# Attention step loops unrolled on the Scalar and Vector engines, weighing done per pair of head steps, and a deeper ring of score-weight buffers

A Trainium2 kernel in raw Bass, reviewed for correctness before it was run.

## The reference

~~~python
import numpy as np
import jax
import jax.numpy as jnp
def _softmax(x, axis=-1):
    return jax.nn.softmax(x, axis=axis)
def _gelu(x):
    return jax.nn.gelu(x, approximate=True)
def _silu(x):
    return jax.nn.silu(x)
def _sigmoid(x):
    return jax.nn.sigmoid(x)
def _layernorm(x, axis=-1, eps=1e-05):
    m = jnp.mean(x, axis=axis, keepdims=True)
    v = jnp.var(x, axis=axis, keepdims=True)
    return (x - m) / jnp.sqrt(v + eps)
def _scatter_add(tgt, idx, src, axis=0):
    return tgt.at[idx].add(src)
def _segment_sum(src, seg, n):
    return jax.ops.segment_sum(src, seg, n)
kernel_name = 'mk_macaron_d1_jaxref_r8_beb9ea'
def setup_inputs(seed: int=0):
    np.random.seed(seed)
    _w = jnp.asarray
    def _L0_attn_setup():
        import jax, jax.numpy as jnp
        import numpy as np
        D_MODEL = 128
        N_HEAD = 16
        HEAD_DIM = D_MODEL // N_HEAD
        EPS = 1e-06
        B, T = (4, 128)
        def _eml(x, agg, eps=EPS):
            return jnp.log(jnp.abs(x) + eps) - jnp.log(agg + eps)
        def _split_heads(t):
            b, s, _ = t.shape
            return t.reshape(b, s, N_HEAD, HEAD_DIM).transpose(0, 2, 1, 3)
        key = jax.random.key(seed)
        k0, k1, k2, k3 = jax.random.split(key, 4)
        x = jax.random.normal(k0, (B, T, D_MODEL), dtype=jnp.float32)
        bound = 0.1 / np.sqrt(D_MODEL)
        w_qkv = jax.random.uniform(k1, (3 * D_MODEL, D_MODEL), jnp.float32, -bound, bound)
        w_ky = jax.random.uniform(k2, (D_MODEL, D_MODEL), jnp.float32, -bound, bound)
        w_proj = jax.random.uniform(k3, (D_MODEL, D_MODEL), jnp.float32, -bound, bound)
        return {'x': x, 'w_qkv': w_qkv, 'w_ky': w_ky, 'w_proj': w_proj}
    _L0_attn_in = _L0_attn_setup()
    def _L0_ffn_setup():
        import jax, jax.numpy as jnp
        import numpy as np
        S, N, D, F, E = (256, 8, 128, 512, 8)
        STD = 0.02
        key = jax.random.key(seed)
        ks = jax.random.split(key, 5)
        x = jax.random.normal(ks[0], (S, N, D), dtype=jnp.float32)
        Wg = jax.random.normal(ks[1], (E, D), dtype=jnp.float32) * STD
        W1 = jax.random.normal(ks[2], (E, F, D), dtype=jnp.float32) * STD
        b1 = jnp.zeros((E, F), dtype=jnp.float32)
        W2 = jax.random.normal(ks[3], (E, D, F), dtype=jnp.float32) * STD
        b2 = jnp.zeros((E, D), dtype=jnp.float32)
        return {'x': x, 'Wg': Wg, 'W1': W1, 'b1': b1, 'W2': W2, 'b2': b2}
    _L0_ffn_in = _L0_ffn_setup()
    _d = {'L0_attn_x': _L0_attn_in['x'], 'L0_attn_w_qkv': _L0_attn_in['w_qkv'], 'L0_attn_w_ky': _L0_attn_in['w_ky'], 'L0_attn_w_proj': _L0_attn_in['w_proj'], 'L0_ffn_Wg': _L0_ffn_in['Wg'], 'L0_ffn_W1': _L0_ffn_in['W1'], 'L0_ffn_b1': _L0_ffn_in['b1'], 'L0_ffn_W2': _L0_ffn_in['W2'], 'L0_ffn_b2': _L0_ffn_in['b2']}
    _x0 = _d['L0_attn_x']
    _d['L0_attn_x'] = jax.random.normal(jax.random.fold_in(jax.random.key(seed), 1), (4, 512, 128), dtype=_x0.dtype)
    del _x0
    return _d
def reference(L0_attn_x, L0_attn_w_qkv, L0_attn_w_ky, L0_attn_w_proj, L0_ffn_Wg, L0_ffn_W1, L0_ffn_b1, L0_ffn_W2, L0_ffn_b2):
    def _L0_attn_ref(x, w_qkv, w_ky, w_proj):
        import jax, jax.numpy as jnp
        import numpy as np
        D_MODEL = 128
        N_HEAD = 16
        HEAD_DIM = D_MODEL // N_HEAD
        EPS = 1e-06
        B, T = (4, 128)
        def _eml(x, agg, eps=EPS):
            return jnp.log(jnp.abs(x) + eps) - jnp.log(agg + eps)
        def _split_heads(t):
            b, s, _ = t.shape
            return t.reshape(b, s, N_HEAD, HEAD_DIM).transpose(0, 2, 1, 3)
        b, t, _ = x.shape
        qkv = x @ w_qkv.T
        q, k, v = jnp.split(qkv, 3, axis=-1)
        q, k, v = (_split_heads(q), _split_heads(k), _split_heads(v))
        scale = 1.0 / np.sqrt(HEAD_DIM)
        L = jnp.einsum('bhqd,bhkd->bhqk', q, k) * scale
        mask = jnp.tril(jnp.ones((t, t), dtype=L.dtype))[None, None]
        k_y = _split_heads(x @ w_ky.T)
        L_y = jnp.einsum('bhqd,bhkd->bhqk', q, k_y) * scale
        agg = jnp.sum(jnp.exp(jnp.clip(L_y, -15.0, 15.0)) * mask, axis=-1, keepdims=True) + EPS
        r = _eml(L, agg)
        w = jax.nn.softplus(r) * mask
        A = w / (jnp.sum(w, axis=-1, keepdims=True) + EPS)
        out = jnp.einsum('bhqk,bhkd->bhqd', A, v)
        out = out.transpose(0, 2, 1, 3).reshape(b, t, D_MODEL)
        return out @ w_proj.T
    def _L0_ffn_ref(x, Wg, W1, b1, W2, b2):
        import jax, jax.numpy as jnp
        import numpy as np
        S, N, D, F, E = (256, 8, 128, 512, 8)
        STD = 0.02
        scores = jnp.einsum('snd,ed->sne', x, Wg)
        prob = jax.nn.softmax(scores, axis=-1)
        top1_idx = jnp.argmax(prob, axis=-1)
        top1_prob = jnp.take_along_axis(prob, top1_idx[..., None], axis=-1)[..., 0]
        y = jnp.zeros_like(x)
        n_experts = Wg.shape[0]
        for e in range(n_experts):
            h = jax.nn.gelu(jnp.einsum('snd,fd->snf', x, W1[e]) + b1[e], approximate=False)
            ye = jnp.einsum('snf,df->snd', h, W2[e]) + b2[e]
            mask = (top1_idx == e)[..., None]
            y = y + jnp.where(mask, ye * top1_prob[..., None], 0.0)
        return y
    x = L0_attn_x
    x = x + 0.5 * _L0_ffn_ref(_layernorm(x, axis=-1), L0_ffn_Wg, L0_ffn_W1, L0_ffn_b1, L0_ffn_W2, L0_ffn_b2)
    x = x + _L0_attn_ref(_layernorm(x, axis=-1), L0_attn_w_qkv, L0_attn_w_ky, L0_attn_w_proj)
    x = x + 0.5 * _L0_ffn_ref(_layernorm(x, axis=-1), L0_ffn_Wg, L0_ffn_W1, L0_ffn_b1, L0_ffn_W2, L0_ffn_b2)
    return x
_drawn_inputs = setup_inputs
def setup_inputs(seed=0):
    import zlib
    import numpy as np
    out = dict(_drawn_inputs(seed))
    spreads = {'L0_ffn_b1': (0.0, 0.8), 'L0_ffn_b2': (0.0, 0.457)}
    factors = {'L0_attn_w_qkv': 8.0,
     'L0_attn_w_ky': 8.0,
     'L0_attn_w_proj': 8.0,
     'L0_ffn_Wg': 2.965,
     'L0_ffn_W1': 5.925,
     'L0_ffn_W2': 5.367}
    for name, (base, spread) in spreads.items():
        noise = np.random.default_rng([zlib.crc32(name.encode()), seed]).standard_normal(out[name].shape)
        drawn = base * np.exp(spread * noise) if base else spread * noise
        out[name] = jnp.asarray(drawn.astype(out[name].dtype))
    for name, factor in factors.items():
        out[name] = (out[name] * factor).astype(out[name].dtype)
    return out
~~~

## The kernel before

This version passed the check below.

Parts that the change does not touch are left out, as marked.

~~~python
import numpy as np
import concourse.bass as bass
from concourse import mybir
from contextlib import ExitStack, contextmanager
P = 128
NT = 16
NB, TB = 4, 4
SEQ = TB * P
E, F = 8, 512
FC = F // P
W1_W = F + FC
RING = 4
NS = NT + E - 1
H, HD = 16, 8
HP = H // 2
TERMS = 3
Q_TERMS = (0, 0, 1, 1, 0, 2)
K_TERMS = (0, 1, 0, 1, 2, 0)
KROWS = HD * len(Q_TERMS)
EXP_AND_LN = 6
EPS = 1e-6
LN_EPS = 1e-5
SCALE = float(1.0 / np.sqrt(HD))
CLIP = 15.0 / SCALE
MASKED = -3.0e4
STEPS = NB * HP
LAG = HP + 4
SEG_J = ((0,), (3, 1), (2,))
SEG_N = (512, 512, 256)
SEG_MASK = (128, 0, 128)
QUAD = 32
PJ_BANK = (0, 4)
QV_BANK = (2, 6)
WEIGH_TILES = ((0,), (1,), (2, 3))
AO_BANK, AO_K, AO_COL = 5, 5, 256
J_OFF = {0: 0, 3: 512, 1: 640, 2: 1024}
HEAD_W = 1280
STACK_DMAS = 16 * 2 * len(Q_TERMS)
GROUPS = -(-NS // 4)
A_AT = HP - 1
R_AT = A_AT + 1
Q_AT = R_AT + 1
C_AT = LAG + HP - 1
V_AT = C_AT + 1
N_AT = LAG + HP + 1
T_AT = N_AT + 1
P_AT = T_AT + 1
X_AT = P_AT + 1
TAIL = STEPS - LAG
TAIL_BANKS = (0, 1, 2, 4, 0, 5)
END_STEP = (NB - 1) * HP + X_AT + 2
LN_PARTS = ((0, 0, 4), (1, 0, 2), (1, 2, 4), (2, 0, 3), (2, 3, 4))
LN_EARLY = (NB - 1) * HP + X_AT - 1
def late(b):
    return int((b + 1) * HP > TAIL)
def leaving(v):
    e = v - 3 if v < TAIL + 3 else v - 4
    return e if e % 2 == 0 and 0 <= e < STEPS and (e < TAIL) == (v < TAIL + 3) else None
def left(v):
    return sum(leaving(u) is not None for u in range(v))
def stretches(stages):
    cuts = {0, 2, 4, 6, 8, LAG, LAG + 2, LAG + 4} | set(range(STEPS, END_STEP + 1, 2))
    for at in stages:
        for b in range(NB):
            s = (b * HP + at) // 2 * 2
            cuts |= {s, s + 2}
    cuts = sorted(c for c in cuts if c <= END_STEP)
    return list(zip(cuts[:-1], cuts[1:]))
@contextmanager
def steps(engine, s0, s1):
    if s1 - s0 == 2:
        yield s0
    else:
        with engine.Fori(s0 // 2, s1 // 2) as m:
            yield m * 2
def build(nc, x_in, wattn_in, wg_in, w1_in, w2_in, b2_in, out):
    f32, bf16, u32, i32 = mybir.dt.float32, mybir.dt.bfloat16, mybir.dt.uint32, mybir.dt.int32
    ALU, ACT, AX = mybir.AluOpType, mybir.ActivationFunctionType, mybir.AxisListType.X
    ds = bass.ds
    ctx = ExitStack()
    with ctx:
        def sb(name, shape, dt=f32):
            return ctx.enter_context(nc.sbuf_tensor(name, shape, dt))
        def sem(name):
            return ctx.enter_context(nc.semaphore(name))
        X = sb("X", [P, NT, P])
        R1 = sb("R1", [P, 8192])
# ... lines 88 to 91 left out
        REM = R1[:, 4096:5120].rearrange("p (r n) -> p r n", r=2)
        WB = R1[:, 0:5120].rearrange("p (r n) -> p r n", r=2)
        QP3 = R1[:, 5120:5888].bitcast(bf16).rearrange("p (t n) -> p t n", t=TERMS)
        AOT = R1[:, 5888:6400]
        AO = R1[:, 6400:6976].rearrange("p (i h c) -> p i h c", i=TB, h=H)
        NUM = R1[:, 6976:7488].rearrange("p (i h c) -> p i h c", i=TB, h=H)
        OT = R1[:, 7488:8000]
        QREM = OT
        stats = R1[:, 8000:8096].rearrange("p (n s) -> p n s", n=NT)
        mv = R1[:, 8096:8128].rearrange("p (n s) -> p n s", n=NT)
        lnt = R1[:, 8128:8192].rearrange("p (k n) -> p k n", k=4)
        R2 = sb("R2", [P, 4608])
        XN1 = R2[:, 0:2048].rearrange("p (n d) -> p n d", n=NT)
        XNT1 = R2[:, 2048:4096]
        R2B = R2[:, :].bitcast(bf16).rearrange("p (r t n) -> p r t n", r=3, t=TERMS)
        R3 = sb("R3", [P, 24576])
        stacks = R3[:, :].bitcast(bf16).rearrange("p (s q n) -> p s q n", s=3, q=HP)
        QS, YS, KS = stacks[:, 0], stacks[:, 1], stacks[:, 2]
        XS = R3[:, 0:NS * P].rearrange("p (s d) -> p s d", s=NS)
        YO = R3[:, 2944:2944 + NS * P].rearrange("p (s d) -> p s d", s=NS)
        YG = R3[:, 20480:22528].rearrange("p (n d) -> p n d", n=NT)
        HT = R3[:, 8960:9984].rearrange("p (r n) -> p r n", r=2)
        BS = R3[0:TERMS, 9984:10496].bitcast(bf16)
        BL = R3[0:E, 12544:12672]
        BR = R3[0:E, 12672:12800]
        BT = R3[0:E, 13824:14016].bitcast(bf16).rearrange("p (t n) -> p t n", t=TERMS)
        XT = R3[:, 14784:15808].rearrange("p (r n) -> p r n", r=2)
# ... lines 119 to 131 left out
        QT = sb("QT", [P, NT, P])
        VF = sb("V", [P, NT * H * (HD + 1) + QUAD])
        V = VF[:, 0:NT * H * (HD + 1)].rearrange("p (n h c) -> p n h c", n=NT, h=H)
        QPS = sb("QPS", [P, 2, HP, SEQ], bf16)
        QB = QPS[:, :, :, :].rearrange("p r q n -> p (r q n)")[:, 0:2 * TERMS * 2 * SEQ]\
# ... lines 137 to 139 left out
        CL = [R2[:, 1536 + a:1536 + a + 2 * n].rearrange("p (r n) -> p r n", r=2)
              for a, n in ((0, P), (2 * P, 2 * P), (6 * P, 3 * P))] + [CL3]
        WA = sb("WA", [P, 5, P])
        WG = sb("WG", [P, E])
# ... lines 144 to 146 left out
        MA = sb("MA", [P, SEQ])
        MB = sb("MB", [P, 5 * P], i32)
# ... lines 149 to 160 left out
        PS = ctx.enter_context(nc.psum_tensor("PS", [P, 8, 512], f32))
        xs_d = nc.dram_tensor("xs_d", (NS * P, P), f32, kind="Internal").ap()
        ys_d = nc.dram_tensor("ys_d", (NS * P, P), f32, kind="Internal").ap()
        bs_d = nc.dram_tensor("bias_terms_d", (TERMS, E * P), bf16, kind="Internal").ap()
# ... lines 165 to 233 left out
        s_vp = sem("v_prefix_scaled")
        s_num = sem("attn_out_ready")
        s_ot = sem("attn_out_transposed")
        s_otc = sem("attn_out_t_copied")
        s_pr = sem("attn_projected")
        s_out = sem("output_stored")
        aggf = agg[:, :, :, :].rearrange("p i par s -> p (i par s)")
        UNITS = ((0, 0), (1, 0), (2, 0), (0, 1), (1, 1), (2, 1))
        WCOL = (0, 2, 3)
        def b_bank(k, alone):
            return TAIL_BANKS[k] if alone else 4 + k % 2
        def weights(v):
            if isinstance(v, int) and v >= TAIL:
                return (R2[:, 0:2 * HEAD_W], WB[:, 0], WB[:, 1])[(v - TAIL) % 3]
            return WB[:, ds(v & 1, 1), :].rearrange("p o n -> p (o n)")
        def av_bank(v):
            return 3 if v >= TAIL and v // 2 % 2 == TAIL // 2 % 2 else 6
        def stack_rows(par, t):
            return slice(64 * par + HD * t, 64 * par + HD * t + HD)
        def half(w):
            return slice(w * 2 * SEQ, (w + 1) * 2 * SEQ)
        def spread(a, axis, n):
            shape = list(a.shape)
            shape[axis] = n
            return a.broadcast_to(shape)
        def ckf(b):
            return ck[:, b % 2, :, :].rearrange("p i h -> p (i h)")
        block = ctx.enter_context(nc.Block())
        def rows_of(terms, term):
            return [t for t in range(len(terms)) if terms[t] == term]
        @block.sync
        def _(sp):
            for b in range(NB):
                sp.dma_start(X[:, b * TB:(b + 1) * TB, :],
                             x_in[b * SEQ:(b + 1) * SEQ, :].rearrange("(n p) d -> p n d", p=P))\
# ... lines 269 to 278 left out
            sp.dma_start(BS, bs_d).then_inc(s_bs, 16)
            def load_w1(r, s, k, first):
                e = sp.value_load(emap[0:1, s:s + 1] if first else emap[0:1, ds(s, 1)],
                                  min_val=0, max_val=E - 1)
# ... lines 283 to 286 left out
            def store_y(r, s):
                sp.wait_ge(s_y, s + (r * NS + 1))
                sp.dma_start(ys_d[ds(s * P, P), :], YO[:, ds(s, 1), :]).then_inc(s_yd, 16)
            def slots(r):
                sp.wait_ge(s_pos, 2 * r + 2)
# ... lines 292 to 322 left out
            for b in range(NB):
                if b >= 2:
                    sp.wait_ge(s_pb, 6 * HP * (b - 1))
                for term, ready in enumerate((s_qhi, s_qmid, s_qlo)):
                    sp.wait_ge(ready, b + 1)
                    for t in rows_of(Q_TERMS, term):
                        for par in range(2):
                            sp.dma_start(QPS[stack_rows(par, t), b % 2, :, :],
                                         QP3[64 * par:64 * par + 64, term, :]).then_inc(s_qps, 16)
            sp.wait_ge(s_pb, 6 * STEPS)
            sp.dma_start(BS, bs_d).then_inc(s_bs, 16)
            sp.wait_ge(s_pr, NB)
            sp.dma_start(W2, w2_in).then_inc(s_w2, 16)
            slots(1)
            for b in range(NB):
                sp.wait_ge(s_xr, NT + NB + TB * (b + 1))
                sp.dma_start(out[b * SEQ:(b + 1) * SEQ, :].rearrange("(n p) d -> p n d", p=P),
                             X[:, b * TB:(b + 1) * TB, :]).then_inc(s_out, 16)
            sp.wait_ge(s_out, 16 * NB)
        @block.gpsimd
        def _(pool):
# ... lines 344 to 352 left out
            ok = dict(allow_small_or_imprecise_dtypes=True)
            pool.iota(em8[:, :], [[1, E]], base=-E, channel_multiplier=0, **ok).then_inc(s_c0, 1)
            pool.iota(j128[:, :], [[P, NT]], base=0, channel_multiplier=0, **ok).then_inc(s_c0, 1)
            pool.iota(lower8[:, :, :], [[1, E], [-1, E]], base=0, channel_multiplier=0, **ok)\
                .then_inc(s_c0, 1)
            pool.iota(slot_no[:, :], [[1, NS]], base=0, channel_multiplier=0, **ok).then_inc(s_c0, 1)
            pool.iota(seen[:, :], [[P, TB]], base=1, channel_multiplier=1, **ok).then_inc(s_c0, 1)
            pool.wait_ge(s_c0, 13)
            pool.affine_select(out=ident[:, :], in_=ident[:, :], compare_op=ALU.not_equal, fill=1.0,
                               base=0, pattern=[[-1, P]], channel_multiplier=1).then_inc(s_c, 1)
            pool.affine_select(out=tri[:, :], in_=tri[:, :], compare_op=ALU.is_ge, fill=0.0,
                               base=0, pattern=[[1, P]], channel_multiplier=-1).then_inc(s_c, 1)
            pool.affine_select(out=utri[:, :], in_=utri[:, :], compare_op=ALU.is_gt, fill=0.0,
                               base=0, pattern=[[1, P]], channel_multiplier=-1).then_inc(s_c, 1)
            pool.affine_select(out=MA[:, SEQ - P:SEQ], in_=MA[:, SEQ - P:SEQ], compare_op=ALU.is_ge,
                               fill=MASKED, base=0, pattern=[[-1, P]], channel_multiplier=1)\
                .then_inc(s_c, 1)
            for at in (0, P):
                pool.affine_select(out=MB[:, at:at + P], in_=MB[:, at:at + P], compare_op=ALU.is_ge,
                                   fill=0, base=0, pattern=[[1, P]], channel_multiplier=-1)\
                    .then_inc(s_c, 1)
            pool.tensor_scalar(lower8[:, :, :], lower8[:, :, :], 0.0, None, ALU.is_gt).then_inc(s_c, 1)
            def scatter(r):
                pool.wait_ge(s_pos, 2 * r + 1)
                if r == 0:
                    pool.wait_ge(s_zd, 16)
                for n in range(NT):
                    pool.indirect_dma_start(xs_d, bass.IndirectOffsetOnAxis(posi[:, n:n + 1], 0),
                                            XN1[:, n, :], None).then_inc(s_sct, 16)
            def gather(r):
                pool.wait_ge(s_yd, 16 * NS * (r + 1))
# ... lines 384 to 401 left out
            def agg_sums(b):
                pool.wait_ge(s_e, 2 * TB * HP * (b + 1))
                a = agg[:, :, :, b * HP:(b + 1) * HP].rearrange("p i par s -> p (i par) s")
                by_pair = [rt[:, k, :].rearrange("p (i s) -> p i s", s=HP) for k in range(2)]
                link(pool.tensor_scalar(by_pair[0], a, 2.0, 5 * EPS, ALU.mult, ALU.add))
                pool.tensor_scalar(by_pair[1], a, 3 * EPS, None, ALU.add).then_inc(s_apre, 1)
            def scale_q(b):
                t4 = rt[:, 1, :]
# ... lines 410 to 416 left out
            def query_part(b):
# ... lines 418 to 424 left out
                link(pool.tensor_tensor(p_, p_, s_, ALU.mult))
                pool.tensor_scalar(ckf(b), p_, 2.0, None, ALU.mult).then_inc(s_ck, 1)
            def key_counts(b):
                pool.wait_ge(s_ck, b + 1)
# ... lines 429 to 432 left out
                link(pool.tensor_tensor(den.rearrange("p (i h) -> p i h", i=TB), ck[:, b % 2, :, :],
                                        seen_h, ALU.mult))
                pool.tensor_scalar(den, den, EPS, None, ALU.add).then_inc(s_dpre, 1)
            def scaled_q_terms(b):
                pool.wait_ge(s_qrem, b + 1)
# ... lines 438 to 442 left out
            def normalise(b):
# ... lines 444 to 449 left out
                pool.tensor_tensor(numf, numf, spread(rt[:, 5, :].rearrange("p (n o) -> p n o", o=1),
                                                      2, HD), ALU.mult).then_inc(s_num, 1)
            for s in range(END_STEP):
                for b in range(NB):
# ... lines 454 to 468 left out
        def _(act):
            def tables(number):
                act.add_instruction(mybir.InstLoadActFuncSet(
                    name=nc.get_next_instruction_name(), act_func_set_id=number,
                    engine=mybir.EngineType.Activation, ins=[], outs=[]))
            def layer_norm(part, xnt):
                k, b0, b1 = LN_PARTS[part]
                act.wait_ge(s_var, part + 1)
                act.activation(lnt[:, 1, b0 * TB:b1 * TB], lnt[:, 0, b0 * TB:b1 * TB], ACT.Sqrt)\
                    .then_inc(s_std, 1)
                for g in range(b0, b1):
                    act.wait_ge(s_tp, NB * k + g + 1)
                    act.activation(xnt[:, g * SEQ:(g + 1) * SEQ], PS[:, g % 2, :], ACT.Copy)\
                        .then_inc(s_xnt, 1)
            def gelu(r, s, k):
                act.wait_ge(s_up, s + (r * NS + 1))
                for c in range(FC):
                    if c == 0 and (not isinstance(s, int) or s >= 2):
                        act.wait_ge(s_dn, s + (r * NS - 1))
                    last = act.activation(HT[:, k % 2, c * P:(c + 1) * P],
                                          PS[:, k % 2, c * P:(c + 1) * P], ACT.Gelu,
                                          bias=W1[:, k, F + c:F + c + 1])
                last.then_inc(s_h, 1)
            def ffn(r):
                act.wait_ge(s_sh, r + 1)
                act.activation(ex, sh, ACT.Exp).then_inc(s_ex, 1)
                for k in range(RING):
                    gelu(r, k, k)
# ... lines 497 to 503 left out
            def first_term(m):
                u, c = m // 2, m % 2
                act.wait_ge(s_pj, m + 1)
                if u == 5:
                    act.wait_ge(s_stk[0], STACK_DMAS)
                act.activation(SP3[u][:, 0, c * SEQ:(c + 1) * SEQ], PS[:, PJ_BANK[m // 6] + c, :],
                               ACT.Copy)\
                    .then_inc(s_hi, 1)
            def second_term(m):
                u, c = m // 2, m % 2
                act.wait_ge(s_rem, m + 1)
                act.activation(SP3[u][:, 1, c * SEQ:(c + 1) * SEQ], REM[:, c, :], ACT.Copy)\
                    .then_inc(s_mid, 1)
            def q_rows(t):
                act.wait_ge(s_qv, t + 1)
                act.activation(QT[:, 2 * t:2 * t + 2, :],
                               PS[:, QV_BANK[t // 4] + t % 2, :]
                               .rearrange("p (n c) -> p n c", n=2)[:, :, 0:P],
                               ACT.Copy).then_inc(s_qc, 1)
            layer_norm(1, XNT2)
            for m in range(7):
# ... lines 525 to 530 left out
            layer_norm(2, XNT2)
            def after(s):
                if s < 6:
                    first_term(6 + s)
                if 1 <= s < 7:
                    second_term(5 + s)
                if s < 4:
                    q_rows(4 + s)
                for b in range(NB):
                    if s == b * HP + T_AT + late(b):
                        act.wait_ge(s_ot, b + 1)
                        act.wait_ge(s_qlo, min(b + 2, NB))
                        act.activation(OT, PS[:, 7, :], ACT.Copy).then_inc(s_otc, 1)
            def first_pass(s, tiles):
                for i in tiles:
                    n = (i + 1) * P
                    act.wait_ge(s_cl, 4 * s + (i + 1))
                    for par in range(2):
                        act.activation(CL[i][:, par, 0:n], CL[i][:, par, 0:n], ACT.Exp,
                                       scale=SCALE,
                                       accum_out=aggf[:, ds(s + (2 * i + par) * STEPS, 1)])\
                            .then_inc(s_e, 1)
            def second_pass(v):
                act.wait_ge(s_abs, 6 * v + 6)
                act.activation(weights(v), weights(v), ACT.Ln, bias=1.0, scale=1.0)\
                    .then_inc(s_ln, 1)
            def av_out(v, tail):
                act.wait_ge(s_av, len(WEIGH_TILES) * (v + 2))
                if tail:
                    act.wait_ge(s_aotp, v // 2)
                act.activation(AOT, PS[:, av_bank(v) if tail else 6, :], ACT.Copy).then_inc(s_aot, 1)
            tables(EXP_AND_LN)
            for s0, s1 in stretches((T_AT,)):
                with steps(act, s0, s1) as base:
                    for odd in range(2):
                        s = base + odd
                        if s0 >= STEPS:
                            if leaving(s - LAG) is not None:
                                av_out(leaving(s - LAG), True)
                        elif odd and s0 >= LAG + 2:
                            av_out(s - LAG - 3, False)
                        if s0 < STEPS:
                            first_pass(s, range(TB))
                        if LAG <= s0 < STEPS + LAG:
                            second_pass(s - LAG)
                        if s1 - s0 == 2:
                            after(s)
            layer_norm(3, XNT1)
            layer_norm(4, XNT1)
            ffn(1)
        @block.vector
        def _(dve):
            done = [0]
            def mark(ins, times=1):
                done[0] += times
                ins.then_inc(s_dve, 1)
            def settle():
                dve.wait_ge(s_dve, done[0])
            def link(ins):
                mark(ins)
                settle()
            def moments(b):
# ... lines 593 to 595 left out
                for n in range(b * TB, (b + 1) * TB):
                    mark(dve.bn_aggr(mv[:, n, :], stats[:, n, :]))
            def layer_norm(part, xn):
                _, b0, b1 = LN_PARTS[part]
                var, std, inv, tmp = (lnt[:, j, b0 * TB:b1 * TB] for j in range(4))
# ... lines 601 to 654 left out
            def slot_out(r, s):
                dve.wait_ge(s_dn, s + (r * NS + 1))
                dve.tensor_copy(YO[:, ds(s, 1), :], PS[:, ds((s & 1) + 6, 1), 0:P]).then_inc(s_y, 1)
            def constants():
                dve.wait_ge(s_b, 16)
# ... lines 660 to 714 left out
            for t in range(4):
                v_rows(t)
            layer_norm(2, XN2)
            def clip_scores(s, i, first):
                n = (i + 1) * P
                dve.wait_ge(s_pa, 4 * s + (i + 1))
                if not first:
                    dve.wait_ge(s_e, 8 * s + (2 * i - 6))
                bank = 2 * (i % 2)
                dve.scalar_tensor_tensor(
                    out=CL[i][:, :, 0:n], in0=PS[:, bank:bank + 2, 0:n], scalar=-CLIP,
                    in1=spread(MA[:, SEQ - n:SEQ].rearrange("p (o n) -> p o n", o=1), 1, 2),
                    op0=ALU.max, op1=ALU.min).then_inc(s_cl, 1)
            def abs_scores(v, k, first, alone):
                par, g = k % 2, k // 2
                n, at = SEG_N[g], par * HEAD_W + 512 * g
                dve.wait_ge(s_pb, 6 * v + (k + 1))
                if alone and v == TAIL and k == 0:
                    dve.wait_ge(s_e, 2 * TB * STEPS)
                    dve.wait_ge(s_stk[2], STACK_DMAS)
                    dve.wait_ge(s_stk[5], STACK_DMAS)
                elif alone and v > TAIL and k in (0, 2):
                    dve.wait_ge(s_av, 3 * (v - 3) + (1 if k == 0 else 3))
                elif k in (0, 2) and not first and not alone:
                    dve.wait_ge(s_av, 3 * v - (5 if k == 0 else 3))
                bank = b_bank(k, alone)
                dve.tensor_tensor(
                    weights(v)[:, at:at + n].bitcast(i32), PS[:, bank, 0:n].bitcast(i32),
                    MB[:, SEG_MASK[g]:SEG_MASK[g] + n], ALU.bitwise_and).then_inc(s_abs, 1)
            def heads_out(v):
                dve.wait_ge(s_aotp, (v >> 1) + 1)
                w = 2 * (HD + 1)
                for par in range(2):
                    at = ((v >> 1) & 3) * w + par * HP * (HD + 1)
                    dve.tensor_copy(
                        AO.rearrange("p i h c -> p i (h c)")[:, :, ds(at, w)],
                        PS[:, AO_BANK, AO_COL:AO_COL + TB * 2 * w].rearrange("p (i r) -> p i r", i=TB)
                        [:, :, par * w:(par + 1) * w]).then_inc(s_ao, 1)
            def v_prefix(b):
                dve.wait_ge(s_cv, b + 1)
                dve.wait_ge(s_ck, b + 1)
                if b:
                    dve.wait_ge(s_ot, b)
                dve.tensor_tensor(NUM.rearrange("p i h c -> p (i h) c"),
                                  PS[:, 7, :].rearrange("p (h c) -> p h c", c=HD),
                                  over_e(ckf(b), HD), ALU.mult).then_inc(s_vp, 1)
            def scaled_q_terms(b):
                dve.wait_ge(s_qt, b + 1)
                if b:
                    dve.wait_ge(s_qps, STACK_DMAS * b)
                dve.tensor_copy(QP3[:, 0, :], PS[:, 7, :]).then_inc(s_qhi, 1)
                dve.wait_ge(s_qhi, b + 1)
                dve.tensor_tensor(QREM, PS[:, 7, :], QP3[:, 0, :], ALU.subtract).then_inc(s_qrem, 1)
            def after(s):
                if 1 <= s < 7:
                    remainder(5 + s)
                if 1 <= s < 5:
                    v_rows(3 + s)
                for b in range(NB):
                    at = s - b * HP
                    if at == R_AT:
                        dve.wait_ge(s_apre, b + 1)
                        dve.reciprocal(rt[:, 0:2, :], rt[:, 0:2, :]).then_inc(s_arec, 1)
                    if at == Q_AT:
                        scaled_q_terms(b)
                    if at == V_AT:
                        v_prefix(b)
                    if at == N_AT + late(b):
                        dve.wait_ge(s_dpre, b + 1)
                        dve.wait_ge(s_ao, HP * (b + 1))
                        den = rt[:, 5, :]
                        link(dve.tensor_tensor(den, den, AO.rearrange("p i h c -> p (i h) c")[:, :, HD],
                                               ALU.add))
                        dve.reciprocal(den, den).then_inc(s_drec, 1)
                    if at == X_AT + late(b):
                        dve.wait_ge(s_pr, b + 1)
                        xb = X[:, b * TB:(b + 1) * TB, :]
                        dve.tensor_tensor(xb, PS[:, 7, :].rearrange("p (n d) -> p n d", n=TB), xb,
                                          ALU.add).then_inc(s_xr, 1)
                        dve.wait_ge(s_xr, NT + b + 1)
                        moments(b)
            dve.wait_ge(s_stk[1], STACK_DMAS)
            for s0, s1 in stretches((R_AT, Q_AT, V_AT, N_AT, X_AT)):
                if s0 == LAG:
                    dve.wait_ge(s_lo, 12)
                with steps(dve, s0, s1) as base:
                    for odd in range(2):
                        s, v = base + odd, base + (odd - LAG)
                        for k in range(6):
                            if s0 < STEPS and k < TB:
                                clip_scores(s, k, s0 == 0 and not odd)
                            if LAG <= s0 < STEPS + LAG:
                                abs_scores(v, k, s0 == LAG, s0 >= STEPS)
                            if k == AO_K and s0 >= STEPS:
                                if leaving(v) is not None:
                                    heads_out(leaving(v))
                            elif k == AO_K and odd and s0 >= LAG + 2:
                                heads_out(v - 3)
                        if s1 - s0 == 2:
                            after(s)
                            if s == LN_EARLY:
                                layer_norm(3, XN1)
            layer_norm(4, XN1)
            ffn(1)
            for b in range(NB):
                residual(1, b)
        @block.tensor
        def _(pe):
            def layer_norm(part, xn):
                k, b0, b1 = LN_PARTS[part]
                for g in range(b0, b1):
                    pe.wait_ge(s_xn, NT * k + TB * (g + 1))
                    if g >= 2:
                        pe.wait_ge(s_xnt, NB * k + g - 1)
                    for j in range(TB):
                        last = pe.transpose(PS[:, g % 2, j * P:(j + 1) * P], xn[:, g * TB + j, :],
                                            ident[:, :])
                    last.then_inc(s_tp, 1)
                    if k != 1 and g:
                        gate(k // 2, g - 1)
                if k != 1 and b1 == NB:
                    gate(k // 2, NB - 1)
            def gate(r, g):
                pe.wait_ge(s_xnt, 2 * NB * r + g + 1)
                for n in range(g * TB, (g + 1) * TB):
                    last = pe.matmul(PS[:, 2, n * E:(n + 1) * E], XNT1[:, n * P:(n + 1) * P], WG[:, :],
# ... lines 841 to 901 left out
            def project(m):
# ... lines 903 to 907 left out
                pe.matmul(PS[:, PJ_BANK[m // 6] + m % 2, :], WA[:, WCOL[which], :], XNT2[:, at:at + SEQ],
                          start=True, stop=True).then_inc(s_pj, 1)
            def q_v_rows(t):
                if t >= 2:
# ... lines 912 to 919 left out
            layer_norm(1, XN2)
            pe.wait_ge(s_xnt, NB + 2)
            for m in range(6):
                project(m)
# ... lines 924 to 927 left out
            layer_norm(2, XN2)
            pe.wait_ge(s_xnt, 2 * NB)
            def scores_a(s, i):
                b, hp, n = s // HP, s % HP, (i + 1) * P
# ... lines 932 to 939 left out
                last.then_inc(s_pa, 1)
            def scores_b(v, k, alone):
                b, hp, par, g = v // HP, v % HP, k % 2, k // 2
                c = 6 * v + k
                if alone:
                    if v == TAIL and k < 3:
                        pe.wait_ge(s_cl, TB * STEPS)
                    else:
                        pe.wait_ge(s_abs, c - (3 if k == 4 else 1 if k == 0 else 5))
                    if k == AO_K and left(v):
                        pe.wait_ge(s_ao, 2 * left(v))
                elif c >= 2:
                    pe.wait_ge(s_abs, c - 1)
                if not alone and k == 1 and v % 2 == 0 and v >= 4:
                    pe.wait_ge(s_ao, v - 2)
                rows = slice(64 * par, 64 * par + KROWS)
                at = 0
                for j in SEG_J[g]:
                    n = SEQ - j * P
                    last = pe.matmul(PS[:, b_bank(k, alone), at:at + n],
                                     KS[rows, hp, (b * TB + j) * P:(b * TB + j + 1) * P],
                                     QPS[rows, b % 2, hp, j * P:SEQ], start=True, stop=True)
                    at += n
                last.then_inc(s_pb, 1)
            def weigh(v, tiles):
                b, hp = v // HP, v % HP
                if tiles[0] == 0:
                    pe.wait_ge(s_ln, v + 1)
                    if v // 2 == TAIL // 2:
                        pe.wait_ge(s_cl, TB * STEPS)
                    elif v >= 2:
                        pe.wait_ge(s_aot, v // 2 - (1 if v >= TAIL else 0))
                for j in tiles:
                    for par in range(2):
                        quad = QUAD * (2 * par + v % 2)
                        at = par * HEAD_W + J_OFF[j]
                        head = ((b * TB + j) * H + par * HP + hp) * (HD + 1)
                        last = pe.matmul(PS[quad:quad + QUAD, av_bank(v), j * P:SEQ],
                                         VF[:, head:head + QUAD],
                                         weights(v)[:, at:at + SEQ - j * P],
                                         start=j == 0, stop=j == TB - 1)
                last.then_inc(s_av, 1)
            def weighed_t(v, step):
                pe.wait_ge(s_aot, v // 2 + 1)
                pe.wait_ge(s_abs, min(6 * step + (0 if step >= TAIL else AO_K - 1), 6 * STEPS))
                if v >= 2:
                    pe.wait_ge(s_ao, v // 2 * 2)
                used = ident[:, :].rearrange("p (q r) -> p q r", r=QUAD)[:, :, 0:HD + 1]
                for i in range(TB):
                    at = AO_COL + i * 4 * (HD + 1)
                    last = pe.matmul(PS[:, AO_BANK, at:at + 4 * (HD + 1)], AOT[:, i * P:(i + 1) * P],
                                     used, start=True, stop=True)
                last.then_inc(s_aotp, 1)
            def v_prefix(b, shift):
                if shift == 0:
                    if b + 1 < NB:
                        pe.wait_ge(s_qrem, b + 2)
                    if b:
# ... lines 998 to 1001 left out
                if shift == TB - 1:
                    last.then_inc(s_cv, 1)
            def after(s):
                if s < 6:
                    project(6 + s)
# ... lines 1007 to 1012 left out
                for b in range(NB):
                    at = s - b * HP
                    if at == Q_AT:
# ... lines 1016 to 1018 left out
                        for i in range(TB):
                            last = pe.transpose(PS[:, 7, i * P:(i + 1) * P], QT[:, b * TB + i, :],
                                                ident[:, :])
                        last.then_inc(s_qt, 1)
                    if at == T_AT + late(b):
                        pe.wait_ge(s_num, b + 1)
# ... lines 1025 to 1036 left out
            for s in range(END_STEP):
                v = s - LAG
                for u, (which, w) in enumerate(UNITS):
                    if (v if which == 2 else s) == w * 2 * HP:
                        pe.wait_ge(s_stk[u], STACK_DMAS)
                if 0 <= v < STEPS and v % HP == 0:
                    pe.wait_ge(s_qps, STACK_DMAS * (v // HP + 1))
                for k in range(6):
                    if s < STEPS and k < TB:
                        scores_a(s, k)
                    if k == AO_K and leaving(v) is not None:
                        weighed_t(leaving(v), v)
                    if 0 <= v < STEPS:
                        scores_b(v, k, s >= STEPS)
                    if k < TB and s % HP == C_AT % HP and 0 <= s - C_AT < STEPS:
                        v_prefix((s - C_AT) // HP, k)
                    if 1 <= v <= STEPS and s < STEPS and k >= 3:
                        weigh(v - 1, WEIGH_TILES[k - 3])
                    if s >= STEPS and k == 2 and v != TAIL + 1 and v - 2 < STEPS:
                        for tiles in WEIGH_TILES:
                            weigh(v - 1 if v == TAIL else v - 2, tiles)
                after(s)
                if s == LN_EARLY:
                    pe.wait_ge(s_cl, TB * STEPS)
                    layer_norm(3, XN1)
            layer_norm(4, XN1)
            ffn(1)
def kernel(L0_attn_x, L0_attn_w_qkv, L0_attn_w_ky, L0_attn_w_proj, L0_ffn_Wg, L0_ffn_W1, L0_ffn_b1,
           L0_ffn_W2, L0_ffn_b2):
    import concourse.bacc as bacc
    from concourse.bass_utils import run_bass_kernel_spmd
    def c(a):
        return np.ascontiguousarray(a)
    wq, wk, wv = np.split(np.asarray(L0_attn_w_qkv), 3, axis=0)
    def by_channel(w):
        return np.transpose(np.asarray(w).reshape(HP, 2, HD, P), (1, 2, 0, 3)).reshape(P, P).T
    def by_head(w):
        return np.transpose(np.asarray(w).reshape(HP, 2, HD, P), (1, 0, 2, 3)).reshape(P, P).T
    proj = np.transpose(np.asarray(L0_attn_w_proj).reshape(P, HP, 2, HD), (2, 1, 3, 0)).reshape(P, P)
    wattn = np.stack([by_channel(wq), by_head(wv), by_channel(L0_attn_w_ky), by_channel(wk), proj], 1)
    arrays = {
# ... lines 1078 to 1086 left out
    args = [nc.dram_tensor(n, a.shape, mybir.dt.from_np(a.dtype), kind="ExternalInput").ap()
            for n, a in arrays.items()]
    out = nc.dram_tensor("out", (NT * P, P), mybir.dt.float32, kind="ExternalOutput").ap()
# ... lines 1090 to 1093 left out
~~~

## The change

The change replaces the hardware loops of the attention pipeline with Python-unrolled steps, so that each step can choose its buffers and waits statically. Score weights rotate through three buffers instead of two (`WB[:, 0]`, `WB[:, 1]` and the new `R2W`), and the tail gains a fourth made from the freed `CL` area and `QT`. The Tensor engine weighs V for two consecutive head steps in one go, in key-tile order 0, 1, 3, 2. Matmuls for all four PSUM quadrants are therefore issued next to each other, and the Scalar engine's `Ln` has more slack.

~~~diff
--- before.py
+++ after.py
@@ -1,8 +1,8 @@
 import numpy as np
 import concourse.bass as bass
 from concourse import mybir
-from contextlib import ExitStack, contextmanager
+from contextlib import ExitStack
 P = 128
 NT = 16
 NB, TB = 4, 4
 SEQ = TB * P
@@ -30,9 +30,9 @@
 SEG_MASK = (128, 0, 128)
 QUAD = 32
 PJ_BANK = (0, 4)
 QV_BANK = (2, 6)
-WEIGH_TILES = ((0,), (1,), (2, 3))
+WEIGH_TILES = (0, 1, 3, 2)
 AO_BANK, AO_K, AO_COL = 5, 5, 256
 J_OFF = {0: 0, 3: 512, 1: 640, 2: 1024}
 HEAD_W = 1280
 STACK_DMAS = 16 * 2 * len(Q_TERMS)
@@ -57,23 +57,8 @@
     e = v - 3 if v < TAIL + 3 else v - 4
     return e if e % 2 == 0 and 0 <= e < STEPS and (e < TAIL) == (v < TAIL + 3) else None
 def left(v):
     return sum(leaving(u) is not None for u in range(v))
-def stretches(stages):
-    cuts = {0, 2, 4, 6, 8, LAG, LAG + 2, LAG + 4} | set(range(STEPS, END_STEP + 1, 2))
-    for at in stages:
-        for b in range(NB):
-            s = (b * HP + at) // 2 * 2
-            cuts |= {s, s + 2}
-    cuts = sorted(c for c in cuts if c <= END_STEP)
-    return list(zip(cuts[:-1], cuts[1:]))
-@contextmanager
-def steps(engine, s0, s1):
-    if s1 - s0 == 2:
-        yield s0
-    else:
-        with engine.Fori(s0 // 2, s1 // 2) as m:
-            yield m * 2
 def build(nc, x_in, wattn_in, wg_in, w1_in, w2_in, b2_in, out):
     f32, bf16, u32, i32 = mybir.dt.float32, mybir.dt.bfloat16, mybir.dt.uint32, mybir.dt.int32
     ALU, ACT, AX = mybir.AluOpType, mybir.ActivationFunctionType, mybir.AxisListType.X
     ds = bass.ds
@@ -102,8 +87,9 @@
         lnt = R1[:, 8128:8192].rearrange("p (k n) -> p k n", k=4)
         R2 = sb("R2", [P, 4608])
         XN1 = R2[:, 0:2048].rearrange("p (n d) -> p n d", n=NT)
         XNT1 = R2[:, 2048:4096]
+        R2W = R2[:, :].rearrange("p (r n) -> p r n", r=3)[:, 0:3:2, 0:HEAD_W]
         R2B = R2[:, :].bitcast(bf16).rearrange("p (r t n) -> p r t n", r=3, t=TERMS)
         R3 = sb("R3", [P, 24576])
         stacks = R3[:, :].bitcast(bf16).rearrange("p (s q n) -> p s q n", s=3, q=HP)
         QS, YS, KS = stacks[:, 0], stacks[:, 1], stacks[:, 2]
@@ -242,11 +228,18 @@
         WCOL = (0, 2, 3)
         def b_bank(k, alone):
             return TAIL_BANKS[k] if alone else 4 + k % 2
         def weights(v):
-            if isinstance(v, int) and v >= TAIL:
-                return (R2[:, 0:2 * HEAD_W], WB[:, 0], WB[:, 1])[(v - TAIL) % 3]
-            return WB[:, ds(v & 1, 1), :].rearrange("p o n -> p (o n)")
+            ring = [wb.rearrange("p (r n) -> p r n", r=2) for wb in (WB[:, 0], WB[:, 1])] + [R2W]
+            if v < TAIL:
+                return ring[v % 3]
+            return ([ring[(TAIL + k) % 3] for k in range(3)] + [None])[(v - TAIL) % 4]
+        def head_weights(v, par):
+            wb = weights(v)
+            if wb is None:
+                return R2[:, 1536:1536 + HEAD_W] if par == 0 else \
+                    QT[:, :, :].rearrange("p n c -> p (n c)")[:, 0:HEAD_W]
+            return wb[:, par]
         def av_bank(v):
             return 3 if v >= TAIL and v // 2 % 2 == TAIL // 2 % 2 else 6
         def stack_rows(par, t):
             return slice(64 * par + HD * t, 64 * par + HD * t + HD)
@@ -551,31 +544,26 @@
                                        accum_out=aggf[:, ds(s + (2 * i + par) * STEPS, 1)])\
                             .then_inc(s_e, 1)
             def second_pass(v):
                 act.wait_ge(s_abs, 6 * v + 6)
-                act.activation(weights(v), weights(v), ACT.Ln, bias=1.0, scale=1.0)\
-                    .then_inc(s_ln, 1)
-            def av_out(v, tail):
-                act.wait_ge(s_av, len(WEIGH_TILES) * (v + 2))
-                if tail:
+                wb = weights(v)
+                for w in ([wb] if wb is not None else [head_weights(v, par) for par in range(2)]):
+                    last = act.activation(w, w, ACT.Ln, bias=1.0, scale=1.0)
+                last.then_inc(s_ln, 1)
+            def av_out(v):
+                act.wait_ge(s_av, TB * (v // 2 + 1))
+                if v:
                     act.wait_ge(s_aotp, v // 2)
-                act.activation(AOT, PS[:, av_bank(v) if tail else 6, :], ACT.Copy).then_inc(s_aot, 1)
+                act.activation(AOT, PS[:, av_bank(v), :], ACT.Copy).then_inc(s_aot, 1)
             tables(EXP_AND_LN)
-            for s0, s1 in stretches((T_AT,)):
-                with steps(act, s0, s1) as base:
-                    for odd in range(2):
-                        s = base + odd
-                        if s0 >= STEPS:
-                            if leaving(s - LAG) is not None:
-                                av_out(leaving(s - LAG), True)
-                        elif odd and s0 >= LAG + 2:
-                            av_out(s - LAG - 3, False)
-                        if s0 < STEPS:
-                            first_pass(s, range(TB))
-                        if LAG <= s0 < STEPS + LAG:
-                            second_pass(s - LAG)
-                        if s1 - s0 == 2:
-                            after(s)
+            for s in range(END_STEP):
+                if leaving(s - LAG) is not None:
+                    av_out(leaving(s - LAG))
+                if s < STEPS:
+                    first_pass(s, range(TB))
+                if LAG <= s < STEPS + LAG:
+                    second_pass(s - LAG)
+                after(s)
             layer_norm(3, XNT1)
             layer_norm(4, XNT1)
             ffn(1)
         @block.vector
@@ -724,31 +712,32 @@
                 dve.scalar_tensor_tensor(
                     out=CL[i][:, :, 0:n], in0=PS[:, bank:bank + 2, 0:n], scalar=-CLIP,
                     in1=spread(MA[:, SEQ - n:SEQ].rearrange("p (o n) -> p o n", o=1), 1, 2),
                     op0=ALU.max, op1=ALU.min).then_inc(s_cl, 1)
-            def abs_scores(v, k, first, alone):
+            def abs_scores(v, k, alone):
                 par, g = k % 2, k // 2
-                n, at = SEG_N[g], par * HEAD_W + 512 * g
+                n, at = SEG_N[g], 512 * g
                 dve.wait_ge(s_pb, 6 * v + (k + 1))
-                if alone and v == TAIL and k == 0:
-                    dve.wait_ge(s_e, 2 * TB * STEPS)
+                last = v - 4 if v >= TAIL + 3 else v - 3
+                if v == 2 and k == 0:
                     dve.wait_ge(s_stk[2], STACK_DMAS)
                     dve.wait_ge(s_stk[5], STACK_DMAS)
-                elif alone and v > TAIL and k in (0, 2):
-                    dve.wait_ge(s_av, 3 * (v - 3) + (1 if k == 0 else 3))
-                elif k in (0, 2) and not first and not alone:
-                    dve.wait_ge(s_av, 3 * v - (5 if k == 0 else 3))
+                elif v == TAIL + 3 and k == 0:
+                    dve.wait_ge(s_e, 2 * TB * STEPS)
+                    dve.wait_ge(s_qt, NB)
+                elif v >= 3 and v != TAIL + 3 and par == 0:
+                    dve.wait_ge(s_av, TB * (last // 2) + (1, 3, 4)[g])
                 bank = b_bank(k, alone)
                 dve.tensor_tensor(
-                    weights(v)[:, at:at + n].bitcast(i32), PS[:, bank, 0:n].bitcast(i32),
+                    head_weights(v, par)[:, at:at + n].bitcast(i32), PS[:, bank, 0:n].bitcast(i32),
                     MB[:, SEG_MASK[g]:SEG_MASK[g] + n], ALU.bitwise_and).then_inc(s_abs, 1)
             def heads_out(v):
-                dve.wait_ge(s_aotp, (v >> 1) + 1)
+                dve.wait_ge(s_aotp, v // 2 + 1)
                 w = 2 * (HD + 1)
                 for par in range(2):
-                    at = ((v >> 1) & 3) * w + par * HP * (HD + 1)
+                    at = v % HP * (HD + 1) + par * HP * (HD + 1)
                     dve.tensor_copy(
-                        AO.rearrange("p i h c -> p i (h c)")[:, :, ds(at, w)],
+                        AO.rearrange("p i h c -> p i (h c)")[:, :, at:at + w],
                         PS[:, AO_BANK, AO_COL:AO_COL + TB * 2 * w].rearrange("p (i r) -> p i r", i=TB)
                         [:, :, par * w:(par + 1) * w]).then_inc(s_ao, 1)
             def v_prefix(b):
                 dve.wait_ge(s_cv, b + 1)
@@ -793,28 +782,23 @@
                                           ALU.add).then_inc(s_xr, 1)
                         dve.wait_ge(s_xr, NT + b + 1)
                         moments(b)
             dve.wait_ge(s_stk[1], STACK_DMAS)
-            for s0, s1 in stretches((R_AT, Q_AT, V_AT, N_AT, X_AT)):
-                if s0 == LAG:
+            for s in range(END_STEP):
+                v = s - LAG
+                if v == 0:
                     dve.wait_ge(s_lo, 12)
-                with steps(dve, s0, s1) as base:
-                    for odd in range(2):
-                        s, v = base + odd, base + (odd - LAG)
-                        for k in range(6):
-                            if s0 < STEPS and k < TB:
-                                clip_scores(s, k, s0 == 0 and not odd)
-                            if LAG <= s0 < STEPS + LAG:
-                                abs_scores(v, k, s0 == LAG, s0 >= STEPS)
-                            if k == AO_K and s0 >= STEPS:
-                                if leaving(v) is not None:
-                                    heads_out(leaving(v))
-                            elif k == AO_K and odd and s0 >= LAG + 2:
-                                heads_out(v - 3)
-                        if s1 - s0 == 2:
-                            after(s)
-                            if s == LN_EARLY:
-                                layer_norm(3, XN1)
+                for k in range(6):
+                    if s < STEPS and k < TB:
+                        clip_scores(s, k, s == 0)
+                    if 0 <= v < STEPS:
+                        abs_scores(v, k, s >= STEPS)
+                    if k == AO_K and leaving(v) is not None:
+                        heads_out(leaving(v))
+                after(s)
+                if s == LN_EARLY:
+                    dve.wait_ge(s_av, TB * STEPS // 2)
+                    layer_norm(3, XN1)
             layer_norm(4, XN1)
             ffn(1)
             for b in range(NB):
                 residual(1, b)
@@ -960,25 +944,25 @@
                                      KS[rows, hp, (b * TB + j) * P:(b * TB + j + 1) * P],
                                      QPS[rows, b % 2, hp, j * P:SEQ], start=True, stop=True)
                     at += n
                 last.then_inc(s_pb, 1)
-            def weigh(v, tiles):
-                b, hp = v // HP, v % HP
-                if tiles[0] == 0:
-                    pe.wait_ge(s_ln, v + 1)
-                    if v // 2 == TAIL // 2:
+            def weigh(v, piece):
+                j = WEIGH_TILES[piece]
+                if piece == 0:
+                    pe.wait_ge(s_ln, v + 2)
+                    if v == TAIL:
                         pe.wait_ge(s_cl, TB * STEPS)
                     elif v >= 2:
                         pe.wait_ge(s_aot, v // 2 - (1 if v >= TAIL else 0))
-                for j in tiles:
+                b = v // HP
+                for u in (v, v + 1):
                     for par in range(2):
-                        quad = QUAD * (2 * par + v % 2)
-                        at = par * HEAD_W + J_OFF[j]
-                        head = ((b * TB + j) * H + par * HP + hp) * (HD + 1)
+                        quad = QUAD * (2 * par + u % 2)
+                        head = ((b * TB + j) * H + par * HP + u % HP) * (HD + 1)
                         last = pe.matmul(PS[quad:quad + QUAD, av_bank(v), j * P:SEQ],
                                          VF[:, head:head + QUAD],
-                                         weights(v)[:, at:at + SEQ - j * P],
-                                         start=j == 0, stop=j == TB - 1)
+                                         head_weights(u, par)[:, J_OFF[j]:J_OFF[j] + SEQ - j * P],
+                                         start=piece == 0, stop=piece == TB - 1)
                 last.then_inc(s_av, 1)
             def weighed_t(v, step):
                 pe.wait_ge(s_aot, v // 2 + 1)
                 pe.wait_ge(s_abs, min(6 * step + (0 if step >= TAIL else AO_K - 1), 6 * STEPS))
@@ -1049,13 +1033,15 @@
                     if 0 <= v < STEPS:
                         scores_b(v, k, s >= STEPS)
                     if k < TB and s % HP == C_AT % HP and 0 <= s - C_AT < STEPS:
                         v_prefix((s - C_AT) // HP, k)
-                    if 1 <= v <= STEPS and s < STEPS and k >= 3:
-                        weigh(v - 1, WEIGH_TILES[k - 3])
-                    if s >= STEPS and k == 2 and v != TAIL + 1 and v - 2 < STEPS:
-                        for tiles in WEIGH_TILES:
-                            weigh(v - 1 if v == TAIL else v - 2, tiles)
+                    if v % 2 == 0 and 2 <= v <= TAIL and k >= 3:
+                        weigh(v - 2, k - 3)
+                    if v % 2 == 1 and 3 <= v <= TAIL + 1 and k == 0:
+                        weigh(v - 3, 3)
+                    if v % 2 == 1 and TAIL + 3 <= v <= STEPS + 1 and k == 2:
+                        for piece in range(TB):
+                            weigh(v - 3, piece)
                 after(s)
                 if s == LN_EARLY:
                     pe.wait_ge(s_cl, TB * STEPS)
                     layer_norm(3, XN1)
~~~

## The check

The check is the build for the chip, then a run in the instruction-level simulator with its race detector on. The run must end, and the outputs must be finite and agree with the reference within bounds. The ways it can end:

A. it passes
B. a data race: two accesses to the same memory (SBUF, PSUM or DRAM) that nothing orders, a PSUM bank conflict among them
C. a semaphore race: a wait that different increments can meet, or an increment or clear that is not ordered with a wait and can change what the wait sees
D. deadlock or hang: instructions wait on each other for ever, whether the build finds the cycle, the simulator stops, or the run times out
E. NaN or inf turns up in an output or on the way
F. wrong values: finite, but they differ from the reference by more than the check allows
G. a read of memory that was never written or still holds another tile's data, or an access out of bounds
H. the build refuses the kernel: no space, an operand or instruction that the hardware rules do not allow, or a check of the builder such as low-precision accumulation
I. the chip stops the program with an error

## The review, before the run

Constants: STEPS=32, LAG=12, TAIL=20, v=s-12, END_STEP=50.

**Weight ring.** `R2W` is R2[0:1280] and R2[3072:4352]. The `CL` tiles occupy 1536:3072, so the two are disjoint. First use is v=2, behind `s_stk[2]` and `s_stk[5]`. The old tail used the same two waits for R2, and they fit the visible `s_stk[0]` and `s_stk[1]` waits.
- For 3≤v<23 the previous owner is v-3, from v=24 it is v-4, and `last` matches both.
- Pieces run j=0,1,3,2. Segments hold {0},{3,1},{2}, so thresholds `(1, 3, 4)[g]` are right.
- v=23 takes R2[1536:2816] and `QT`, behind `s_e`≥256 and `s_qt`≥4. v=27 waits on pair 22, which is correct.

**s_av counts.** Pairs 0..18 run at v+2 (three pieces) and v+3 (one piece). Pairs 20..30 run at v+3. That is 16×4=64, which matches `TB * STEPS // 2`. `av_out` waits 4·(v//2+1).

**Deadlock.** At odd v, ACT blocks in `av_out(v-3)` until PE issues `weigh(v-3, 3)` at k=0. At k=0 PE needs `s_abs`≥6v-1 and earlier clips from the step before, plus the waits of `v_prefix` at v=7 and v=15, which DVE meets in earlier steps. `weigh(v-2, 0)` needs `s_ln`≥v, which is `second_pass(v-1)`. In the tail, `weigh(20)` at v=23 needs `s_ln`≥22, and `weigh(30)` at v=33 needs 32. No cycle was found.

**Accumulation.** Each head writes its own 32-partition quadrant, and `start` is set on the first piece only. Banks 6 and 3 are released through `s_aot`. Bank 3's first use waits `s_cl`≥128. Safe.

**AO and LayerNorm.** `leaving(v)` gives the same schedule as before. `heads_out` offsets are equal to the old ones. `layer_norm(3, XN1)` is behind `s_av`≥64. Safe.

**Score banks at the switch to the tail.** This place deserves the least trust. `scores_b` is untouched, but the code around it moved. In the main phase k=4 uses bank 4 (`4 + k % 2`); in the tail k=3 uses bank 4 (`TAIL_BANKS`).
- `scores_b(19, 4)` has c=118. DVE reads it in `abs_scores(19, 4)`, which raises `s_abs` to 119.
- `scores_b(20, 3)` has c=123 and waits `c - 5` = 118. That covers `abs_scores(19, 3)` only; reuse of bank 4 needs 119. Distance six holds inside the tail, but across the switch it is five.

The old code hid this. At v=20, k=2 it ran `weigh(19)`, which waits `s_ln`≥20. `second_pass(19)` waits `s_abs`≥120, so bank 4 was drained before k=3. Now nothing is weighed at k=2 of v=20. `weigh(18, 0)`, which also waits `s_ln`≥20, stands after `scores_b` in the k=3 iteration, one matmul group too late.

Other PE waits in between do not cover it:
- `weighed_t(16, 19)` and `scores_b(19, 5)` both wait `s_abs`≥118.
- The `s_cl`≥128 wait of k<3 is met by `clip_scores(31, 3)`, which DVE issues before `abs_scores(19, 4)`.
- `s_aot`≥9 comes from ACT after `second_pass(18)`, so it implies only 114. Any wait in `after(31)` on the OT copy made at step 30 reaches no further.

A PE write of bank 4 is thus unordered with a DVE read of the same bytes. The PSUM page of the Trainium skill says a matmul write and a VectorE read of one bank and quadrant must be semaphore-ordered.

In time the read probably ends first, because PE still has `weighed_t`, `scores_b(19, 5)` and three score groups to run. Values would likely be right. A detector that follows ordering rather than clock time should still report it.

The other seams hold. (20,4) waits 121 for bank 0, (20,5) waits 120 for bank 5 plus `s_ao`≥18, and (21,0) waits 125.

**Build.** The step slice `0:3:2` and 3-D `Ln` operands look legal. Numerics change only in summation order.

Chances: A 21%, B 68%, C 2%, D 3%, E 1%, F 1%, G 1%, H 2%, I 1%.

Forecast: B

## The result

The version failed with a data race.

~~~text
PsumBankConflict: PSUM bank conflict (core 0): PE WRITE(PS) and the earlier DVE READ(PS) both use PSUM bank 4, partitions 0-31, and nothing orders them: the earlier instruction is DVE instruction #504 and engine PE is only synchronized with DVE instructions through #503. Two engines may not access one 2048-byte PSUM bank within the same 32-partition quadrant at the same time, reads included and whether or not their bytes overlap (here partitions 0-127 on DVE and 0-127 on PE): the bank is one single-ported RAM per partition and the hardware does not arbitrate. On trn2 the NEFF runs to completion and NRT reports TRAINIUM_NC_ERROR_TYPE_PSUM_COLLISION (NRT_EXEC_COMPLETED_WITH_ERR, code 1004), a colliding read can return corrupted data and a colliding Activation or DVE write is mostly dropped; measured for every pairing of a PE write, an Activation read or write and a DVE read or write in one block, clean across quadrants and across banks. Order the two with a semaphore wait, or put them on different banks. (neuron-cc's scheduler fences such pairs, in a pass concourse does not run; Tile serializes the accesses to each PSUM bank.)
Prior Instruction I-3159 : DVE TensorTensor wait:S[av_done]>=36 out=[dt.int32@R1_set+3584:[[8192, 128], [1, 256]]] in=[dt.int32@PS_set+2048:[[4096, 128], [1, 256]], dt.int32@MB_set+128:[[640, 128], [1, 256]]] op=AluOpType.bitwise_and  update:S[abs_done]++1
Current Instruction I-6080 :  PE Matmult wait:S[abs_done]>=118 out=[dt.float32@PS_set+2048:[[4096, 128], [1, 128]]] in=[dt.bfloat16@QPS_set+526720:[[8192, 48], [1, 128]], dt.bfloat16@R3_set+3188096:[[49152, 48], [1, 128]]] start_tensor_calc=True stop_tensor_calc=True tile_size=(64, 128) tile_position=(64, 0) 
~~~

## The repair

A later version passed the same check. Against the failing version:

~~~diff
--- before.py
+++ after.py
@@ -923,19 +923,20 @@
                                      YS[rows, hp, b * SEQ:b * SEQ + n], start=True, stop=True)
                 last.then_inc(s_pa, 1)
             def scores_b(v, k, alone):
                 b, hp, par, g = v // HP, v % HP, k % 2, k // 2
                 c = 6 * v + k
                 if alone:
                     if v == TAIL and k < 3:
                         pe.wait_ge(s_cl, TB * STEPS)
                     else:
-                        pe.wait_ge(s_abs, c - (3 if k == 4 else 1 if k == 0 else 5))
+                        pe.wait_ge(s_abs, c - (1 if k == 0 else 3 if k == 4 else
+                                               4 if k == 3 and v == TAIL else 5))
                     if k == AO_K and left(v):
                         pe.wait_ge(s_ao, 2 * left(v))
                 elif c >= 2:
                     pe.wait_ge(s_abs, c - 1)
                 if not alone and k == 1 and v % 2 == 0 and v >= 4:
                     pe.wait_ge(s_ao, v - 2)
                 rows = slice(64 * par, 64 * par + KROWS)
                 at = 0
                 for j in SEG_J[g]:
~~~

## Why

**The two instructions.** The tool text pins both trips by arithmetic.

The reader is a DVE `bitwise_and`, so it comes from `abs_scores`. Its input `PS_set+2048` with 256 columns starts at element 4·512, which is bank 4. The mask at `MB_set+128` and n=256 make it g=2. Bank 4 then fits k=4 with `4 + k % 2`, outside the tail. Its output `R1_set+3584` is 2560+1024, the par=0 part of `WB[:, 1]`, which is ring slot 1. The wait `av_done>=36` is `TB * (last // 2) + (1, 3, 4)[g]` with last=16. Together these give v=19, k=4. Completing it raises `s_abs` to 6·19+5 = 119.

The writer is a PE matmul with `abs_done>=118`, bank 4, 128 columns and tile position (64, 0). That is the j=3 piece of `SEG_J[1]` for par=1: `scores_b(20, 3)`, where `TAIL_BANKS[3]` is 4.

**The arithmetic.** For v=20, k=3, c is 123, and the wait is `c - (3 if k == 4 else 1 if k == 0 else 5)`, that is 118. The value 118 is reached by `abs_scores(19, 3)`. DVE issues `abs_scores(19, 4)` directly after it, since k=4 has no `clip_scores`. This is the message's "#504", with PE synchronised "through #503".

The constant 5 is right inside the tail, where bank 4 returns every six pieces. Across the switch from `4 + k % 2` to `TAIL_BANKS`, bank 4 passes from (19, 4) to (20, 3), only five pieces apart, so 119 is needed.

**Why it raced only now.** The expression in `scores_b` is the same before and after the change. Earlier, at v == TAIL and k == 2, PE ran `weigh(v - 1 if v == TAIL else v - 2, tiles)`, hence `weigh(19)`, which began with `pe.wait_ge(s_ln, v + 1)`, that is 20. ACT reaches `s_ln` 20 in `second_pass(19)`, after `act.wait_ge(s_abs, 6 * v + 6)`, that is 120. PE was therefore ordered after the bank 4 read before it came to k=3.

The change deleted that call. Its replacement, `if v % 2 == 0 and 2 <= v <= TAIL and k >= 3: weigh(v - 2, k - 3)`, also waits `s_ln`≥20 at v=20. It stands after `scores_b(v, k, ...)` in the k=3 iteration, so the write precedes the wait.

The other visible PE waits in between reach no further. `weighed_t(16, 19)` and `scores_b(19, 5)` ask `s_abs`≥118. `s_cl`≥128 is met by `clip_scores(31, 3)`, which precedes the read in DVE order.

**The repair.** The added case `4 if k == 3 and v == TAIL else 5` makes the wait 119, the increment carried by the conflicting read itself. It cures the race, because PE cannot write bank 4 until that read has completed. It adds no cycle: `abs_scores(19, 4)` needs `s_pb`≥119 and `s_av`≥36, and both are produced earlier in PE order, by `scores_b(19, 4)` and `weigh(16, 3)`. The reordering of the k == 0 and k == 4 cases changes no value. Ring, pairing and loop unrolling are untouched, and the later version passed.

**Not settled.** No run shows whether read and write would overlap in time, nor what the outputs would have been.

## On a chip

It could do harm: the Trainium skill's PSUM page states that a TensorE write and a VectorE read of one bank and quadrant at the same time raise a collision error (status 1004) and that the read mostly returns wrong data; the tool message gives the same code and says that a colliding read can return corrupted data. By the code, the write also replaces columns that the read needs (the reported matmul covers the first 128 of its 256). Whether the two would overlap in time on a chip is not shown, since PE still has several matmul groups to issue before that write.

## The review in hindsight

The forecast was B and the review named the exact pair: the `abs_scores(19, 4)` read against the `scores_b(20, 3)` write of bank 4.

The deciding step was to work out an unchanged wait at the seam between two bank maps: "Distance six holds inside the tail, but across the switch it is five." It then asked what had supplied the missing count. It found the deleted `weigh(19)` with its `s_ln`≥20 and saw that the new `weigh(18, 0)` comes "one matmul group too late". It closed the alternatives one by one: `weighed_t`, `s_cl`, `s_aot`.

The tool's wait value 118 and its synchronisation one DVE instruction short match that arithmetic. The remark that the read would probably end first in time is neither confirmed nor refuted by the run.

## What to carry to other kernels

When a change moves or deletes a call that contains a semaphore wait, list what that wait also ordered for the later instructions of the same engine, in lines the diff does not touch. Recompute each "count minus constant" wait at the step where the bank map switches, because a reuse distance that is right inside each phase can be shorter across the seam. A wait that stands after the write in program order does not protect it, even in the same loop iteration.
